# A change to a kernel

A Trainium2 kernel in Tile for eight cores. Each change is traced through the code before it is run; then its result is given, and at the end why.

## The reference

~~~python
import numpy as np
import jax
import jax.numpy as jnp
def _softmax(x, axis=-1):
    return jax.nn.softmax(x, axis=axis)
def _gelu(x):
    return jax.nn.gelu(x, approximate=True)
def _silu(x):
    return jax.nn.silu(x)
def _sigmoid(x):
    return jax.nn.sigmoid(x)
def _layernorm(x, axis=-1, eps=1e-5):
    m = jnp.mean(x, axis=axis, keepdims=True)
    v = jnp.var(x, axis=axis, keepdims=True)
    return (x - m) / jnp.sqrt(v + eps)
def _scatter_add(tgt, idx, src, axis=0):
    return tgt.at[idx].add(src)
def _segment_sum(src, seg, n):
    return jax.ops.segment_sum(src, seg, n)
kernel_name = 'mk_conv_preact_d1_conv_nhwc64_7823ad'
def setup_float32(seed: int = 0):
    np.random.seed(seed)
    _w = jnp.asarray
    def _rec_inputs():
        import jax
        import jax.numpy as jnp
        _gk = jax.random.key(0)
        x = -0.000125 + 0.9999 * jax.random.normal(jax.random.fold_in(_gk, 1), (8, 256, 256, 64), jnp.float32)
        return x
    x = _rec_inputs()
    def _L0_conv_setup():
        import jax, jax.numpy as jnp
        import numpy as np
        N, R, IN_DIM, OUT_DIM, MODE = (8, 256, 64, 64, 32)
        key = jax.random.key(0)
        k_x, k_w0, k_w1, k_rw, k_rb = jax.random.split(key, 5)
        scale = 1.0 / (IN_DIM * OUT_DIM) * np.sqrt(IN_DIM + OUT_DIM)
        return {'x': jax.random.normal(k_x, (N, R, R, IN_DIM), dtype=jnp.float32), 'w0': jax.random.normal(k_w0, (MODE, MODE, IN_DIM, OUT_DIM, 2), dtype=jnp.float32) * scale, 'w1': jax.random.normal(k_w1, (MODE, MODE, IN_DIM, OUT_DIM, 2), dtype=jnp.float32) * scale, 'res_w': jax.random.normal(k_rw, (IN_DIM, OUT_DIM), dtype=jnp.float32) * 0.05, 'res_b': jax.random.normal(k_rb, (OUT_DIM,), dtype=jnp.float32) * 0.05}
    _L0_conv_all = _L0_conv_setup()
    _L0_conv_in = {k: v for k, v in _L0_conv_all.items() if k in ('w0', 'w1', 'res_w', 'res_b', )}
    del _L0_conv_all
    return {
        "x": x,
        "L0_conv_w0": _L0_conv_in["w0"],
        "L0_conv_w1": _L0_conv_in["w1"],
        "L0_conv_res_w": _L0_conv_in["res_w"],
        "L0_conv_res_b": _L0_conv_in["res_b"],
    }
def reference_float32(x, L0_conv_w0, L0_conv_w1, L0_conv_res_w, L0_conv_res_b):
    import jax
    import jax.numpy as jnp
    def _L0_conv_ref(x, w0, w1, res_w, res_b):
        import jax, jax.numpy as jnp
        import numpy as np
        N, R, IN_DIM, OUT_DIM, MODE = (8, 256, 64, 64, 32)
        n, r, _, in_dim = x.shape
        m = w0.shape[0]
        rc = r // 2 + 1
        out_dim = w0.shape[3]
        res = jnp.einsum('nhwi,io->nhwo', x, res_w) + res_b
        xt = jnp.transpose(x, (0, 3, 1, 2))
        x_ft = jnp.fft.rfft2(xt, s=(r, r), norm='ortho')
        blk0 = x_ft[:, :, :m, :m]
        blk1 = x_ft[:, :, r - m:, :m]
        W0 = w0[..., 0] + 1j * w0[..., 1]
        W1 = w1[..., 0] + 1j * w1[..., 1]
        out0 = jnp.einsum('nixy,xyio->noxy', blk0, W0)
        out1 = jnp.einsum('nixy,xyio->noxy', blk1, W1)
        out_ft = jnp.zeros((n, out_dim, r, rc), dtype=out0.dtype)
        out_ft = out_ft.at[:, :, :m, :m].set(out0)
        out_ft = out_ft.at[:, :, r - m:, :m].set(out1)
        y = jnp.fft.irfft2(out_ft, s=(r, r), norm='ortho')
        y = jnp.transpose(y, (0, 2, 3, 1))
        return jax.nn.silu(y + res)
    def _gn(v, G=32, eps=1e-5):
        B_, H_, W_, C_ = v.shape
        g = v.reshape(B_, H_, W_, G, C_ // G)
        m = jnp.mean(g, axis=(1, 2, 4), keepdims=True)
        s = jnp.var(g, axis=(1, 2, 4), keepdims=True)
        return ((g - m) / jnp.sqrt(s + eps)).reshape(v.shape)
    def _ln_c(v, eps=1e-6):
        m = jnp.mean(v, axis=-1, keepdims=True)
        s = jnp.var(v, axis=-1, keepdims=True)
        return (v - m) / jnp.sqrt(s + eps)
    def _ln_t(v, eps=1e-5):
        m = jnp.mean(v, axis=-1, keepdims=True)
        s = jnp.var(v, axis=-1, keepdims=True)
        return (v - m) / jnp.sqrt(s + eps)
    def _to_tokens(v):
        B_, H_, W_, C_ = v.shape
        return v.reshape(B_, H_ * W_, C_)
    def _from_tokens(t, like):
        return t.reshape(like.shape)
    x = x + _L0_conv_ref(_gn(x), L0_conv_w0, L0_conv_w1, L0_conv_res_w, L0_conv_res_b)
    return x
_drawn_inputs = setup_float32
def setup_float32(seed=0):
    import zlib
    import numpy as np
    out = dict(_drawn_inputs(seed))
    spreads = {}
    factors = {'L0_conv_w0': 8.0, 'L0_conv_w1': 8.0}
    for name, (base, spread) in spreads.items():
        noise = np.random.default_rng([zlib.crc32(name.encode()), seed]).standard_normal(out[name].shape)
        drawn = base * np.exp(spread * noise) if base else spread * noise
        out[name] = jnp.asarray(drawn.astype(out[name].dtype))
    for name, factor in factors.items():
        out[name] = (out[name] * factor).astype(out[name].dtype)
    return out
def setup_inputs():
    return {k: jnp.asarray(v).astype(jnp.bfloat16) for k, v in setup_float32(0).items()}
def reference(**inputs):
    out = reference_float32(**{k: v.astype(jnp.float32) for k, v in inputs.items()})
    return jax.tree.map(lambda v: v.astype(jnp.bfloat16), out)
~~~

## The kernel

This version passes the check below.

~~~python
import numpy as np
import ml_dtypes
from concourse import bass, mybir
from concourse.libnrt import PhysicalAddress, get_dma_mask_from_physical, logical_to_physical_core_id
ET = mybir.EngineType
AF = mybir.ActivationFunctionType
OP = mybir.AluOpType
BF = mybir.dt.bfloat16
F32 = mybir.dt.float32
AXES = ("core_a", "core_b", "hbm")
GROUPS = [list(range(8))]
CW = 16
HW = 8
POOLBD = 0b11010100
DVU = ()
NS = 33 * 64
def input_shard_spec():
    return {
        "x": (None, "core_a", None, None),
        "L0_conv_w0": (None, AXES, None, None, None),
        "L0_conv_w1": (None, AXES, None, None, None),
    }
def _consts():
    t = 2 * np.pi / 256
    w = np.arange(256)
    sp = np.zeros((128, 2, 128))
    sq = np.zeros((128, 2, 128))
    for S in range(8):
        for sg in range(2):
            for ri in range(2):
                for y in range(4):
                    m = S * 16 + y * 4 + sg * 2 + ri
                    ph = t * (4 * S + y) * w
                    c, s = np.cos(ph) / 16, np.sin(ph) / 16
                    p = c if ri == 0 else -s
                    if ri == 0:
                        q = -s if sg == 0 else s
                    else:
                        q = -c if sg == 0 else c
                    sp[:, :, m] = p.reshape(2, 128).T
                    sq[:, :, m] = q.reshape(2, 128).T
    grp = np.zeros((2, 32, 2, 4, 32))
    ex = np.zeros((4, 32, 2, 32, 2))
    for g in range(32):
        grp[:, g, :, :, g] = 1
        ex[0, g, :, g, :] = 1
    msk = np.zeros((4, 32, 8, 4))
    for y in range(4):
        msk[y, :, :, y] = 1
    g = np.zeros((8, 2, 4, 2, 2, 256))
    for R in range(8):
        for y in range(4):
            ky = 4 * R + y
            cf = (1 if ky == 0 else 2) / 16
            c, s = cf * np.cos(t * ky * w), cf * np.sin(t * ky * w)
            g[R, 0, y, 0] = c, s
            g[R, 1, y, 0] = -s, c
            g[R, 0, y, 1] = -s, c
            g[R, 1, y, 1] = -c, -s
    g = g.reshape(64, 1024)
    cb = np.concatenate(
        [sp.reshape(128, 256), sq.reshape(128, 256), grp.reshape(128, 128), np.ones((128, 128)), ex.reshape(128, 128),
         np.eye(128), msk.reshape(128, 32), np.concatenate([g, g], 0)], 1)
    cr = np.zeros((8, 128, 66 + 512 + 5 + 32 + 32))
    p = np.arange(128)
    for r in range(8):
        q, j = r // 4, r % 4
        h = 128 * q + p
        k = np.arange(33)
        cr[r, :, 0:33] = np.cos(t * np.outer(h, k)) / 16
        cr[r, :, 33:66] = np.sin(t * np.outer(h, k)) / 16
        m = np.arange(64)
        kx = np.where(m < 32, m, m - 64)
        th = t * np.outer(kx, h)
        gh = np.zeros((2, 64, 2, 2, 128))
        for par in range(2):
            gh[par, :, par, 0] = np.cos(th) / 16
            gh[par, :, par, 1] = -np.sin(th) / 16
        cr[r, :, 66:578] = gh.reshape(128, 512)
        own = np.zeros((4, 8, 4, 5))
        for R in range(8):
            own[0, R, 0, R % 4] = 1
            if R % 4 == j:
                own[0, R, 0, 4] = 1
        cr[r, :, 578:583] = own.reshape(128, 5)
        if r == 0:
            fm = np.zeros((4, 32, 4, 2, 4))
            fm[0, :, :, 0, 0] = -256
            cr[r, :, 583:615] = fm.reshape(128, 32)
            bb = np.zeros((4, 2, 4))
            bb[:, 0, 0] = 256
            cr[r, 0, 615:647] = bb.reshape(32)
    return cb.astype(ml_dtypes.bfloat16), cr.astype(ml_dtypes.bfloat16)
def bcast(ap, dims):
    return bass.AP(ap.tensor, ap.offset, [list(ap.ap[0])] + [list(d) for d in dims])
def kernel(tc, ins, outs):
    nc = tc.nc
    x, out = ins["x"], outs[0]
    w0, w1, resw, resb = ins["L0_conv_w0"], ins["L0_conv_w1"], ins["L0_conv_res_w"], ins["L0_conv_res_b"]
    cb_np, cr_np = _consts()
    cb_d = nc.inline_tensor(cb_np, name="cbtab")
    cr_d = nc.inline_tensor(cr_np, name="crtab")
    NCB, NCR = cb_np.shape[1], cr_np.shape[2]
    pid = nc.sync.partition_id()
    img = pid % 4
    with tc.sbuf_pool(name="sb", bufs=1) as pool, tc.psum_pool(name="ps", bufs=1) as psum:
        cr = pool.tile([128, NCR], BF, name="cr")
        cb = pool.tile([128, NCB], BF, name="cb")
        xt = [pool.tile([128, 256, 64], BF, name=f"xt{b}") for b in range(2)]
        wt = [pool.tile([128, 32, 2, 64, 2], BF, name=f"wt{i}") for i in range(2)]
        rws = pool.tile([128, 2, 64], BF, name="rws")
        rwm = pool.tile([128, 2, 64, 2], BF, name="rwm")
        rw0 = pool.tile([128, 128], BF, name="rw0")
        bia = pool.tile([1, 64], BF, name="bia")
        bi2 = pool.tile([1, 64, 2], BF, name="bi2")
        oin = pool.tile([128, 2, 64, 64], BF, name="oin")
        pw = pool.tile([128, 5], F32, name="pw")
        def loadx(b, i):
            nc.sync.dma_start(out=xt[b][:, i * 64:(i + 1) * 64, :], in_=x[bass.ds(img + 4 * b, 1), :, i * 64:(i + 1) * 64, :].rearrange("a p w c -> p (a w) c"))
        def loadw(i, a):
            wi = (w0, w1)[i].rearrange("x y (h l) o r -> (y h) x (l o r)", l=2)
            nc.sync.dma_start(out=wt[i][:, a * 16:(a + 1) * 16].rearrange("p x l o r -> p x (l o r)"), in_=wi[:, a * 16:(a + 1) * 16])
        def loads1(Ts):
            for dst in (wt[0][0:1, 16, 0, 0, 0:1], wt[1][0:1, 0, 0, 0, 0:1], xt[1][0:1, 0, 0:1]):
                nc.gpsimd.tensor_copy(out=dst, in_=Ts[0:1, 511:512])
            loadw(0, 1)
            loadw(1, 0)
            nc.sync.dma_start(out=rw0[0:64, 0:64], in_=resw[:, :])
            nc.sync.dma_start(out=rw0[64:128, 64:128], in_=resw[:, :])
            for i in range(3):
                loadx(1, i)
        def loads2(osb):
            nc.gpsimd.tensor_copy(out=xt[1][0:1, 192, 0:1], in_=osb[0:1, 1, 63, 39:40])
            loadx(1, 3)
        def loadc(i):
            a, b = ((0, 66), (66, NCR))[i]
            nc.sync.dma_start(out=cr[:, a:b], in_=cr_d[bass.ds(pid, 1), :, a:b].rearrange("a p f -> p (a f)"))
        def loadb(i):
            a, b = ((0, 768), (768, NCB))[i]
            nc.sync.dma_start(out=cb[:, a:b], in_=cb_d[:, a:b])
        loadc(0)
        loadx(0, 0)
        loadx(0, 1)
        loadb(0)
        loadx(0, 2)
        loadx(0, 3)
        nc.gpsimd.memset(rws[:], 0.0)
        nc.gpsimd.memset(rwm[:], 0.0)
        nc.gpsimd.memset(rw0[:], 0.0)
        nc.gpsimd.memset(bi2[:], 0.0)
        nc.gpsimd.memset(pw[:], -0.5)
        loadc(1)
        loadb(1)
        loadw(0, 0)
        loadw(1, 1)
        nc.sync.dma_start(out=rws[0:32], in_=resw.rearrange("(h l) o -> h l o", l=2))
        nc.sync.dma_start(out=bia[:], in_=resb[:].rearrange("(a o) -> a o", a=1))
        c_sp = cb[:, 0:256].rearrange("p (h m) -> p h m", h=2)
        c_sq = cb[:, 256:512].rearrange("p (h m) -> p h m", h=2)
        c_grp = cb[:, 512:640]
        c_ones = cb[:, 640:768]
        c_ex = cb[:, 768:896]
        c_id = cb[:, 896:1024]
        c_msk = cb[:, 1024:1056].rearrange("p (j e) -> p j e", j=4)
        c_g = cb[:, 1056:2080].rearrange("p (a r w) -> p a r w", a=2, r=2)
        c_fh = cr[:, 0:66]
        c_gh = cr[:, 66:578].rearrange("p (a r h) -> p a r h", a=2, r=2)
        c_own = cr[:, 578:583]
        c_fm = cr[:, 583:615].rearrange("p (j e) -> p j e", j=4)
        c_b = cr[0:1, 615:647]
        rwB = [None, None]
        cnt = [0]
        def evac(o, i):
            cnt[0] += 1
            if cnt[0] % 2:
                nc.scalar.copy(out=o, in_=i)
            else:
                nc.vector.tensor_copy(out=o, in_=i)
        def pa():
            return psum.tile([128, 2, 512], F32, name="pa", tag="pa", bufs=2)
        def pb():
            return psum.tile([128, 512], F32, name="pb", tag="pb", bufs=3)
        def fw_sqv(b, i, tag="sqt"):
            X = xt[b]
            sqt = pool.tile([128, 1024], BF, name="sqt", tag=tag, bufs=2)
            xs = X[:, i * 16:(i + 1) * 16, :].rearrange("p w c -> p (w c)")
            nc.vector.tensor_mul(sqt[:], xs, xs)
            return sqt
        def fw_sqm(acc, i, sqt):
            for a in range(8):
                nc.tensor.matmul(acc[:, 0:1], lhsT=sqt[:, a * 128:(a + 1) * 128], rhs=c_ones[:, 0:1], start=(i == 0 and a == 0),
                                 stop=(i == 15 and a == 7))
        def fw_sq(b, acc, i):
            fw_sqm(acc, i, fw_sqv(b, i))
        CG = [(0, 7), (7, 7), (14, 7), (21, 7), (28, 6), (34, 6), (40, 6), (46, 6), (52, 6), (58, 6)]
        def fw_s1(b, B, wh, g, eng=0):
            X = xt[b]
            c0, n = CG[g]
            p = pb()
            for c in range(n):
                nc.tensor.matmul(p[:, c * 66:c * 66 + 66], lhsT=X[:, wh * 128:(wh + 1) * 128, c0 + c], rhs=c_fh, start=True, stop=True)
            o_, i_ = B[:, wh, c0:c0 + n].rearrange("p c k -> p (c k)"), p[:, 0:n * 66]
            if eng == 0:
                nc.scalar.copy(out=o_, in_=i_)
            else:
                nc.vector.tensor_copy(out=o_, in_=i_)
        def fw_s2(B, p, k0, n, whs):
            for wh in whs:
                for pq, st in ((0, c_sp), (33, c_sq)):
                    nc.tensor.matmul(p, lhsT=st[:, wh], rhs=B[:, wh, :, pq + k0:pq + k0 + n].rearrange("p (h l) k -> p k l h", l=2),
                                     start=(wh == 0 and pq == 0), stop=(wh == 1 and pq == 33))
        def fw_stat1(acc):
            sv = pool.tile([128, 2], BF, name="sv", tag="sv", bufs=1)
            nc.vector.tensor_copy(out=sv[:, 0:1], in_=acc[:, 0:1])
            nc.vector.tensor_sub(sv[:, 1:2], acc[:, 0:1], sv[:, 0:1])
            return sv
        def fw_stat2(B, T, sv):
            sm = pb()
            n = 0
            for wh in range(2):
                for l in range(2):
                    nc.tensor.matmul(sm[:, 128:256], lhsT=c_ones, rhs=bcast(B[:, wh, l, 0:1], [[0, 4], [132, 32]]), start=(n == 0), stop=(n == 3))
                    n += 1
            for hl in range(2):
                nc.tensor.matmul(sm[:, 0:128], lhsT=bcast(sv[:, hl:hl + 1], [[0, 128]]), rhs=c_grp, start=(hl == 0), stop=(hl == 1))
            nc.vector.tensor_copy(out=T[:, 0:256], in_=sm[:, 0:256])
            nc.vector.tensor_sub(T[:, 256:512], sm[:, 0:256], T[:, 0:256])
        def newT():
            return pool.tile([128, NS], BF, name="T", tag="T", bufs=1), pool.tile([128, 512], BF, name="Ts", tag="Ts", bufs=1)
        def newB():
            return pool.tile([128, 2, 64, 66], BF, name="B", tag="B", bufs=1)
        def newacc():
            return psum.tile([128, 512], F32, name="acc", tag="acc", bufs=1)
        def warm(n):
            p = pb()
            for _ in range(n):
                nc.tensor.matmul(p[:], lhsT=xt[0][:, 0:2, :].rearrange("p w c -> p (w c)"), rhs=xt[0][:, 0:8, :].rearrange("p w c -> p (w c)"),
                                 start=True, stop=True)
        def forward0():
            B, (T, Ts), acc = newB(), newT(), newacc()
            ta = [pa(), pa()]
            warm(9)
            sqs = {}
            def sv(*ids):
                for i in ids:
                    sqs[i] = fw_sqv(0, i, ("sqt", "xT", "sl")[i % 6 // 2])
            def sm(*ids):
                for i in ids:
                    fw_sqm(acc, i, sqs[i])
            sv(0, 1, 2, 3, 4, 5)
            mids = ({1: (0, 1), 3: (2, 3), 5: (4,), 6: (5,), 8: (6, 7)}, {1: (8, 9), 3: (10, 11), 7: (12, 13), 8: (14,)})
            dves = ({1: (6,), 3: (7,), 5: (8, 9), 6: (10, 11)}, {0: (12, 13), 3: (14,), 6: (15,)})
            for wh in range(2):
                for g in range(10):
                    fw_s1(0, B, wh, g, 1 if g in (2, 5, 8) else 0)
                    sm(*mids[wh].get(g, ()))
                    sv(*dves[wh].get(g, ()))
                    if g in (3, 7):
                        warm(1)
                if wh:
                    sm(15)
                    sv_ = fw_stat1(acc)
                for g in (0, 2, 1, 3):
                    fw_s2(B, ta[g // 2][:, g % 2], g * 8, 8, (wh,))
            p = pb()
            fw_s2(B, p[:, 0:64], 32, 1, (0, 1))
            for h in range(2):
                nc.scalar.copy(out=T[:, h * 512:h * 512 + 512], in_=ta[0][:, h])
                nc.vector.tensor_copy(out=T[:, 1024 + h * 512:1536 + h * 512], in_=ta[1][:, h])
            nc.scalar.copy(out=T[:, 2048:2112], in_=p[:, 0:64])
            fw_stat2(B, Ts, sv_)
            warm(12)
            return T, Ts
        PAT1 = "R (S y r) f -> S (y R r) f"
        PAT2 = "R (S r) f -> S (R r) f"
        def newrc():
            return pool.tile([128, NS], BF, name="rc", tag="rc", bufs=1), pool.tile([128, 512], BF, name="rcs", tag="rcs", bufs=1)
        def a2a1(T, Ts, first):
            rc, rcs = newrc()
            with tc.collective(replica_groups=GROUPS, shared_outs=[rc[:], rcs[:]], sems=2, stream="x") as cc:
                inc = cc.remote_dma_broadcast_einops(rc[:], T[:], remote_sem=cc.sems[0], rearrange=PAT1, sizes={"y": 4})
                inc2 = cc.remote_dma_broadcast_einops(rcs[:], Ts[:], remote_sem=cc.sems[1], rearrange=PAT1, sizes={"y": 4})
                if first:
                    loads1(Ts)
                cc.wait_inc(cc.sems[0], inc, acquire=[rc[:]])
                cc.wait_inc(cc.sems[1], inc2, acquire=[rcs[:]])
            return rc, rcs
        def a2a2(b, osb):
            src = osb[:].rearrange("p a o m -> p (a o m)")
            dst = oin[64 * b:64 * b + 64].rearrange("p a o m -> p (a o m)")
            with tc.collective(replica_groups=GROUPS, shared_outs=[dst], sems=1, stream="x") as cc:
                inc = cc.remote_dma_broadcast_einops(dst, src, remote_sem=cc.sems[0], rearrange=PAT2)
                if b == 0:
                    loads2(osb)
                cc.wait_inc(cc.sems[0], inc, acquire=[dst])
        def mix(b, rc, rcs):
            rT = pool.tile([128, 66, 32], BF, name="rT", tag="T", bufs=1)
            t1 = pool.tile([128, 66, 2, 8], BF, name="t1", tag="sqt", bufs=2)
            dt_ = pool.tile([128, 66, 2, 32], BF, name="dt", tag="dt", bufs=1)
            osb = pool.tile([64, 2, 64, 64], BF, name="osb", tag="B", bufs=1)
            R4 = pool.tile([128, 32], BF, name="R4", tag="R4", bufs=1)
            dm = pool.tile([128, 32], BF, name="dm", tag="dm", bufs=1)
            me = pool.tile([128, 4, 5], F32, name="me", tag="me", bufs=1)
            rs = pool.tile([128, 2], BF, name="rs", tag="rs", bufs=1)
            def tr(h):
                u = slice(0, 34) if h == 0 else slice(34, 66)
                nc.vector.transpose(out=rT[:, u].rearrange("p u f -> p (u f)"), in_=rc[:, u.start * 32:u.stop * 32])
                rv = rT[:, u].rearrange("p u (q j s r) -> p u q j s r", q=2, j=4, s=2)
                for sg in range(2):
                    nc.vector.tensor_add(t1[:, u, sg].rearrange("p u (j r) -> p u j r", j=4), rv[:, :, 0, :, sg], rv[:, :, 1, :, sg])
            def bd(eng, sg, k0):
                u = slice(2 * k0, 2 * k0 + 16)
                eng.tensor_tensor(out=dt_[:, u, sg].rearrange("p u (e y) -> p u e y", y=4), in0=bcast(t1[:, 2 * k0, sg, 0:1], [[16, 16], [1, 8], [0, 4]]),
                                  in1=bcast(R4[:, 0:1], [[0, 16], [4, 8], [1, 4]]), op=OP.mult)
            tr(0)
            yield None
            sp = pb()
            spv = sp[:, 0:10].rearrange("p (t c) -> p t c", t=2)
            for t in range(2):
                for hl in range(2):
                    o = hl * 256 + t * 128
                    nc.tensor.matmul(spv[:, t], lhsT=rcs[:, o:o + 128], rhs=c_own, start=(hl == 0), stop=(hl == 1))
            nc.vector.tensor_scalar(out=me[:, 0], in0=spv[:, 1], scalar1=16.0 / 131072, scalar2=None, op0=OP.mult)
            nc.vector.tensor_mul(me[:, 1], me[:, 0], me[:, 0])
            nc.vector.scalar_tensor_tensor(out=me[:, 1], in0=spv[:, 0], scalar=1.0 / 131072, in1=me[:, 1], op0=OP.mult, op1=OP.subtract)
            nc.vector.tensor_scalar(out=me[:, 1], in0=me[:, 1], scalar1=0.0, scalar2=1e-5, op0=OP.max, op1=OP.add)
            nc.gpsimd.tensor_tensor(out=me[:, 2], in0=me[:, 1], in1=pw[:], op=OP.pow)
            tr(1)
            yield None
            nc.vector.tensor_tensor(out=R4[:].rearrange("p (j e) -> p j e", j=4), in0=c_msk, in1=bcast(me[:, 2, 0:1], [[1, 4], [0, 8]]), op=OP.mult)
            nc.vector.tensor_mul(me[:, 3], me[:, 0], me[:, 2])
            nc.vector.tensor_tensor(out=dm[:].rearrange("p (j e) -> p j e", j=4), in0=c_fm, in1=bcast(me[:, 3, 0:1], [[1, 4], [0, 8]]), op=OP.mult)
            if b == 0:
                nc.gpsimd.tensor_copy(out=rwm[0:32, :, :, 0], in_=rws[0:32])
                nc.gpsimd.tensor_copy(out=bi2[:, :, 0], in_=bia[:])
            def residual():
                nc.vector.tensor_copy(out=rs[:, 0:1], in_=me[:, 2, 4:5])
                nc.vector.tensor_sub(rs[:, 1:2], me[:, 2, 4:5], rs[:, 0:1])
                ps_ = pb()
                for hl in range(2):
                    nc.tensor.matmul(ps_[:, 0:1], lhsT=c_ex, rhs=rs[:, hl:hl + 1], start=(hl == 0), stop=(hl == 1))
                rsc = pool.tile([128, 1], F32, name="rsc", tag="rsc", bufs=1)
                nc.vector.tensor_copy(out=rsc[:], in_=ps_[:, 0:1])
                rb = pool.tile([128, 128], BF, name="rb", tag="rb", bufs=2)
                nc.vector.tensor_scalar(out=rb[:], in0=rw0[:], scalar1=rsc[:, 0:1], scalar2=None, op0=OP.mult)
                rwB[b] = rb
            units, blocks = [], []
            for hf in range(2):
                for sg in range(2):
                    xh = hf if sg == 0 else 1 - hf
                    blk = [xh * 16, xh * 16 + 8] if sg == 0 else [xh * 16 + 8, xh * 16]
                    for x0 in blk:
                        blocks.append((sg, x0))
                    if b == 0:
                        units += [(sg, x0 + d, 4, 0) for x0 in blk for d in (0, 4)]
                    else:
                        units += [(sg, x0 + d, 4, 1 if (sg, x0, d) in DVU else 0) for x0 in blk for d in (0, 4)]
            pbd = POOLBD if b == 0 else 0
            def bdi(i):
                sg, x0 = blocks[i]
                bd(nc.gpsimd if (pbd >> i) & 1 else nc.vector, sg, x0 if sg == 0 else 25 - x0)
            for i in range(8):
                if (pbd >> i) & 1:
                    bdi(i)
            done = [0]
            def bdv(n):
                while done[0] < min(n, 8):
                    if not (pbd >> done[0]) & 1:
                        bdi(done[0])
                    done[0] += 1
            bdv(2)
            if b == 0:
                warm(4)
            else:
                yield None
            for i, (sg, x0, nx, eng) in enumerate(units):
                bdv(blocks.index((sg, x0 // 8 * 8)) + 3)
                p = pb() if nx == 4 else pa()
                pv = p[:] if nx == 4 else p[:].rearrange("p a f -> p (a f)")
                for xi in range(nx):
                    xx = x0 + xi
                    k = xx if sg == 0 else 32 - xx
                    o = pv[0:32, xi * 128:xi * 128 + 128]
                    mm = [(dt_[:, 2 * k + l, sg], wt[sg][:, xx, l].rearrange("p o r -> p (o r)")) for l in range(2)]
                    if sg == 0 and xx == 0:
                        for l in range(2):
                            mm.append((dm[:], wt[0][:, 0, l].rearrange("p o r -> p (o r)")))
                            mm.append((dm[:], rwm[:, l].rearrange("p o r -> p (o r)")))
                        mm.append((c_b, bi2[:].rearrange("p o r -> p (o r)")))
                    for n_, (lh, rh) in enumerate(mm):
                        nc.tensor.matmul(o, lhsT=lh, rhs=rh, start=(n_ == 0), stop=(n_ == len(mm) - 1))
                src = pv[0:32].rearrange("p (x o r) -> p x r o", x=nx, r=2)
                dst = osb[0:32, :, :, sg * 32 + x0:sg * 32 + x0 + nx].rearrange("p r o x -> p x r o")
                if eng == 0:
                    nc.scalar.copy(out=dst, in_=src)
                else:
                    nc.vector.tensor_copy(out=dst, in_=src)
                if i % 2:
                    xa = sg * 32 + x0 // 8 * 8
                    nc.vector.tensor_copy(out=osb[32:64, :, :, xa:xa + 8], in_=osb[0:32, :, :, xa:xa + 8])
                if i == (4 if b else len(units) - 1):
                    residual()
                yield None
            yield osb
        vt, xTt = {}, {}
        def whalf(b, g, h):
            if h == 0:
                vt[b, g] = pool.tile([128, 2, 32, 32], BF, name="V", tag="V", bufs=2)
            V = vt[b, g]
            bp = slice(64 * b, 64 * b + 64)
            for a in range(2):
                o0 = 16 * h + 8 * a
                p = pb()
                for o_ in range(8):
                    op_ = o0 + o_
                    for rw in range(2):
                        nc.tensor.matmul(p[:, o_ * 64:o_ * 64 + 64].rearrange("p (r w) -> p r w", r=2),
                                         lhsT=oin[bp, rw, 2 * op_:2 * op_ + 2].rearrange("p a m -> p (a m)"),
                                         rhs=c_g[bp, rw, :, g * 32:(g + 1) * 32], start=(rw == 0), stop=(rw == 1))
                o_ = V[:, :, :, o0:o0 + 8].rearrange("p r w o -> p o (r w)")
                i_ = p[:].rearrange("p (o f) -> p o f", o=8)
                if a == 0:
                    nc.scalar.copy(out=o_, in_=i_)
                else:
                    nc.vector.tensor_copy(out=o_, in_=i_)
        def xpose(b, j):
            X = xt[b]
            w0_ = j * CW
            tp = psum.tile([128, 8, 128], BF, name="tp", tag="pb", bufs=3)
            for a in range(8):
                nc.tensor.transpose(tp[:, a], X[:, w0_ + 2 * a:w0_ + 2 * a + 2, :].rearrange("p w c -> p (w c)"), c_id)
            xT = pool.tile([128, 8, 128], BF, name="xT", tag="xT", bufs=2)
            nc.vector.tensor_copy(out=xT[:], in_=tp[:])
            xTt[b, j] = xT
        def hpart(b, j, p, wa, nw):
            V, xT = vt[b, j // 2], xTt[b, j]
            wl = (j * CW + wa) % 32
            pv = p.rearrange("p (w o r) -> p w o r", w=nw, r=2)
            for par in range(2):
                for ri in range(2):
                    nc.tensor.matmul(pv[:, :, :, par], lhsT=c_gh[:, par, ri], rhs=V[:, ri, wl:wl + nw, :],
                                     start=(par == 0 and ri == 0), stop=False, skip_group_check=True)
            for e in range(nw // 2):
                nc.tensor.matmul(p[:, e * 128:(e + 1) * 128], lhsT=xT[:, wa // 2 + e], rhs=rwB[b][:], start=False, stop=(e == nw // 2 - 1), skip_group_check=True)
        def hinv(b, j):
            p = pa()
            for a in range(2):
                hpart(b, j, p[:, a], 8 * a, 8)
            return p
        def silu1(p, nw):
            sl = pool.tile([128, CW * 64], BF, name="sl", tag="sl", bufs=2)
            nc.scalar.activation(out=sl[:, 0:nw * 64], in_=p, func=AF.Silu)
            return sl
        def silu(p, w0_, nw):
            sl = pool.tile([128, CW * 64], BF, name="sl", tag="sl", bufs=2)
            nc.scalar.activation(out=sl[:, 0:nw * 64], in_=p[:].rearrange("p a f -> p (a f)")[:, w0_ * 64:(w0_ + nw) * 64], func=AF.Silu)
            return sl
        nr = [0]
        def rnd(b, w0_, nw, sl, so):
            FW = nw * 64
            rv = pool.tile([128, 8, HW * 64], BF, name="rv", tag="rv", bufs=4)[:, :, 0:FW]
            nc.vector.tensor_add(rv[:, 0], sl[:, so * 64:so * 64 + FW], xt[b][:, w0_:w0_ + nw, :].rearrange("p w c -> p (w c)"))
            nr[0] += 1
            with tc.collective(replica_groups=GROUPS, shared_outs=[rv[:, 1:8]], sems=1, stream=f"r{nr[0] % 3}", alternate_barrier_sems=True) as cc:
                for arm in tc.SwitchCoreId([ET.Pool, ET.SP], n=128):
                    r = arm.logical % 8
                    me = arm.pa
                    tgt = PhysicalAddress.from_phys(logical_to_physical_core_id(arm.logical - r))
                    if r:
                        cc.remote_dma(rv[:, 2 * (r % 4) + r // 4], rv[:, 0], remote_sem=cc.sems[0], pid=tgt.pnc, routing_id=tgt.rid,
                                      dma_engine_mask=get_dma_mask_from_physical(me.phys, tgt.phys))
                    else:
                        cc.wait_entry_barrier(synchronizes=[rv[:, 1:8]])
                        tot = 0
                        for s in range(1, 8):
                            tot += bin(get_dma_mask_from_physical(logical_to_physical_core_id(arm.logical + s), me.phys)).count("1")
                        cc.wait_inc(cc.sems[0], tot, acquire=[rv[:, 1:8]])
                        ov = out.rearrange("(b j) (q p) w c -> b p (j q) (w c)", b=2, q=2)[b][:, :, w0_ * 64:(w0_ + nw) * 64]
                        nc.sync.dma_start(out=ov, in_=rv)
        NR = 256 // CW
        def batch1():
            B, (T, Ts), acc = newB(), newT(), newacc()
            g = 0
            for j in range(8):
                sq = [fw_sqv(1, 2 * j), fw_sqv(1, 2 * j + 1)]
                yield None
                for _ in range(3):
                    if g < 20:
                        fw_s1(1, B, g // 10, g % 10)
                        g += 1
                for i in range(2):
                    fw_sqm(acc, 2 * j + i, sq[i])
                if j == 7:
                    for k0 in range(0, 33, 8):
                        n = min(8, 33 - k0)
                        p = pb()
                        fw_s2(B, p[:, 0:n * 64], k0, n, (0, 1))
                        evac(T[:, k0 * 64:(k0 + n) * 64], p[:, 0:n * 64])
                    fw_stat2(B, Ts, fw_stat1(acc))
                    rc1 = a2a1(T, Ts, False)
                yield None
            m = mix(1, *rc1)
            for j in range(8, 14):
                yield None
                for _ in range((0, 2, 4, 4, 4, 6)[j - 8]):
                    o1 = next(m)
                if j == 13:
                    a2a2(1, o1)
                yield None
        def nxt(b, j):
            j += 1
            return (b, j) if j < NR else (b + 1, 0)
        with tc.manual_schedule(engines={ET.PE, ET.Activation, ET.DVE}):
            tw = pool.tile([1, 2], F32, name="tw")
            nc.vector.memset(tw[:], 0.0)
            nc.scalar.activation(out=tw[:, 0:1], in_=tw[:, 1:2], func=AF.Silu)
            rc = a2a1(*forward0(), True)
            for osb in mix(0, *rc):
                pass
            a2a2(0, osb)
            xpose(0, 0)
            xpose(0, 1)
            warm(14)
            whalf(0, 0, 0)
            whalf(0, 0, 1)
            g1 = batch1()
            warm(2)
            for b in range(2):
                for j in range(NR):
                    w0_ = j * CW
                    if b == 0:
                        next(g1, None)
                    if (b, j) == (0, 0):
                        p = pb()
                        hpart(0, 0, p[:, 0:256], 0, 4)
                        sl = silu1(p[:, 0:256], 4)
                        rnd(b, w0_, 4, sl, 0)
                        p = pa()
                        hpart(0, 0, p[:, 0, 256:512], 4, 4)
                        hpart(0, 0, p[:, 1], 8, 8)
                        sl = silu(p, 4, 12)
                        rnd(b, w0_ + 4, 4, sl, 0)
                        rnd(b, w0_ + 8, 8, sl, 4)
                        pn = hinv(0, 1)
                        xpose(0, 2)
                    else:
                        if j + 1 < NR:
                            pn = hinv(b, j + 1)
                        nb, nj = nxt(*nxt(b, j)) if (b, j) != (1, NR - 1) else (2, 0)
                        if nb < 2:
                            xpose(nb, nj)
                        sl = silu(p, 0, 16)
                        rnd(b, w0_, 8, sl, 0)
                        rnd(b, w0_ + 8, 8, sl, 8)
                    if j == 0:
                        whalf(b, 1, 0)
                    if j < NR - 3:
                        whalf(b, (j + 1) // 2 + 1, (j + 1) % 2)
                    if b == 0:
                        next(g1, None)
                    if (b, j) == (0, NR - 1):
                        assert next(g1, "end") == "end"
                        whalf(1, 0, 0)
                        whalf(1, 0, 1)
                        pn = hinv(1, 0)
                    p = pn
~~~

## The check

Each version is built for the chip and then run in the instruction-level simulator with its race detector on. The run must end, and the outputs must be finite and agree with the reference within bounds. A version can fail by a data race, a semaphore race, a deadlock, NaN or inf, wrong values, a read of memory that it has not written, or a refusal by the build. The simulator fills memory that was never written with NaN and refuses most reads of bytes that still belong to an earlier tile. Tile gives a tile its slot at its first write; tiles of one tag take their slots in the order in which the code first writes them, while other ready work may be reordered; a deadlock over slots is found when the kernel is built.

## Change 1, to the kernel above

~~~diff
--- before.py
+++ after.py
@@ -12,7 +12,7 @@
 CW = 16
 HW = 8
 POOLBD = 0b11010100
-DVU = ()
+DVU = ((1, 24, 4), (1, 16, 4), (0, 24, 0), (1, 8, 4))
 NS = 33 * 64
 def input_shard_spec():
     return {
@@ -122,7 +122,7 @@
             nc.sync.dma_start(out=wt[i][:, a * 16:(a + 1) * 16].rearrange("p x l o r -> p x (l o r)"), in_=wi[:, a * 16:(a + 1) * 16])
         def loads1(Ts):
             for dst in (wt[0][0:1, 16, 0, 0, 0:1], wt[1][0:1, 0, 0, 0, 0:1], xt[1][0:1, 0, 0:1]):
-                nc.gpsimd.tensor_copy(out=dst, in_=Ts[0:1, 511:512])
+                nc.gpsimd.tensor_copy(out=dst, in_=Ts[0:1, 2111:2112])
             loadw(0, 1)
             loadw(1, 0)
             nc.sync.dma_start(out=rw0[0:64, 0:64], in_=resw[:, :])
@@ -225,21 +225,23 @@
                 nc.tensor.matmul(sm[:, 0:128], lhsT=bcast(sv[:, hl:hl + 1], [[0, 128]]), rhs=c_grp, start=(hl == 0), stop=(hl == 1))
             nc.vector.tensor_copy(out=T[:, 0:256], in_=sm[:, 0:256])
             nc.vector.tensor_sub(T[:, 256:512], sm[:, 0:256], T[:, 0:256])
+        def prep():
+            nc.gpsimd.tensor_copy(out=rwm[0:32, :, :, 0], in_=rws[0:32])
+            nc.gpsimd.tensor_copy(out=bi2[:, :, 0], in_=bia[:])
         def newT():
             return pool.tile([128, NS], BF, name="T", tag="T", bufs=1), pool.tile([128, 512], BF, name="Ts", tag="Ts", bufs=1)
         def newB():
             return pool.tile([128, 2, 64, 66], BF, name="B", tag="B", bufs=1)
         def newacc():
             return psum.tile([128, 512], F32, name="acc", tag="acc", bufs=1)
-        def warm(n):
-            p = pb()
+        def warm(n, d):
             for _ in range(n):
-                nc.tensor.matmul(p[:], lhsT=xt[0][:, 0:2, :].rearrange("p w c -> p (w c)"), rhs=xt[0][:, 0:8, :].rearrange("p w c -> p (w c)"),
-                                 start=True, stop=True)
+                nc.tensor.matmul(d[:, 8:512], lhsT=xt[0][:, 0:2, :].rearrange("p w c -> p (w c)"),
+                                 rhs=xt[0][:, 0:8, :].rearrange("p w c -> p (w c)")[:, 8:512], start=True, stop=True, skip_group_check=True)
         def forward0():
             B, (T, Ts), acc = newB(), newT(), newacc()
             ta = [pa(), pa()]
-            warm(9)
+            warm(9, acc)
             sqs = {}
             def sv(*ids):
                 for i in ids:
@@ -255,21 +257,22 @@
                     fw_s1(0, B, wh, g, 1 if g in (2, 5, 8) else 0)
                     sm(*mids[wh].get(g, ()))
                     sv(*dves[wh].get(g, ()))
-                    if g in (3, 7):
-                        warm(1)
+                    if g in (2, 4, 7):
+                        warm(1, acc)
                 if wh:
                     sm(15)
                     sv_ = fw_stat1(acc)
                 for g in (0, 2, 1, 3):
                     fw_s2(B, ta[g // 2][:, g % 2], g * 8, 8, (wh,))
+                    if wh and g == 2:
+                        fw_stat2(B, Ts, sv_)
             p = pb()
             fw_s2(B, p[:, 0:64], 32, 1, (0, 1))
             for h in range(2):
                 nc.scalar.copy(out=T[:, h * 512:h * 512 + 512], in_=ta[0][:, h])
                 nc.vector.tensor_copy(out=T[:, 1024 + h * 512:1536 + h * 512], in_=ta[1][:, h])
             nc.scalar.copy(out=T[:, 2048:2112], in_=p[:, 0:64])
-            fw_stat2(B, Ts, sv_)
-            warm(12)
+            warm(12, newacc())
             return T, Ts
         PAT1 = "R (S y r) f -> S (y R r) f"
         PAT2 = "R (S r) f -> S (R r) f"
@@ -278,12 +281,12 @@
         def a2a1(T, Ts, first):
             rc, rcs = newrc()
             with tc.collective(replica_groups=GROUPS, shared_outs=[rc[:], rcs[:]], sems=2, stream="x") as cc:
+                inc2 = cc.remote_dma_broadcast_einops(rcs[:], Ts[:], remote_sem=cc.sems[1], rearrange=PAT1, sizes={"y": 4})
                 inc = cc.remote_dma_broadcast_einops(rc[:], T[:], remote_sem=cc.sems[0], rearrange=PAT1, sizes={"y": 4})
-                inc2 = cc.remote_dma_broadcast_einops(rcs[:], Ts[:], remote_sem=cc.sems[1], rearrange=PAT1, sizes={"y": 4})
                 if first:
-                    loads1(Ts)
+                    loads1(T)
+                cc.wait_inc(cc.sems[1], inc2, acquire=[rcs[:]])
                 cc.wait_inc(cc.sems[0], inc, acquire=[rc[:]])
-                cc.wait_inc(cc.sems[1], inc2, acquire=[rcs[:]])
             return rc, rcs
         def a2a2(b, osb):
             src = osb[:].rearrange("p a o m -> p (a o m)")
@@ -312,8 +315,6 @@
                 u = slice(2 * k0, 2 * k0 + 16)
                 eng.tensor_tensor(out=dt_[:, u, sg].rearrange("p u (e y) -> p u e y", y=4), in0=bcast(t1[:, 2 * k0, sg, 0:1], [[16, 16], [1, 8], [0, 4]]),
                                   in1=bcast(R4[:, 0:1], [[0, 16], [4, 8], [1, 4]]), op=OP.mult)
-            tr(0)
-            yield None
             sp = pb()
             spv = sp[:, 0:10].rearrange("p (t c) -> p t c", t=2)
             for t in range(2):
@@ -325,14 +326,13 @@
             nc.vector.scalar_tensor_tensor(out=me[:, 1], in0=spv[:, 0], scalar=1.0 / 131072, in1=me[:, 1], op0=OP.mult, op1=OP.subtract)
             nc.vector.tensor_scalar(out=me[:, 1], in0=me[:, 1], scalar1=0.0, scalar2=1e-5, op0=OP.max, op1=OP.add)
             nc.gpsimd.tensor_tensor(out=me[:, 2], in0=me[:, 1], in1=pw[:], op=OP.pow)
-            tr(1)
+            if b == 0:
+                warm(10, newacc())
+            tr(0)
             yield None
             nc.vector.tensor_tensor(out=R4[:].rearrange("p (j e) -> p j e", j=4), in0=c_msk, in1=bcast(me[:, 2, 0:1], [[1, 4], [0, 8]]), op=OP.mult)
             nc.vector.tensor_mul(me[:, 3], me[:, 0], me[:, 2])
             nc.vector.tensor_tensor(out=dm[:].rearrange("p (j e) -> p j e", j=4), in0=c_fm, in1=bcast(me[:, 3, 0:1], [[1, 4], [0, 8]]), op=OP.mult)
-            if b == 0:
-                nc.gpsimd.tensor_copy(out=rwm[0:32, :, :, 0], in_=rws[0:32])
-                nc.gpsimd.tensor_copy(out=bi2[:, :, 0], in_=bia[:])
             def residual():
                 nc.vector.tensor_copy(out=rs[:, 0:1], in_=me[:, 2, 4:5])
                 nc.vector.tensor_sub(rs[:, 1:2], me[:, 2, 4:5], rs[:, 0:1])
@@ -352,16 +352,13 @@
                     for x0 in blk:
                         blocks.append((sg, x0))
                     if b == 0:
+                        units += [(sg, x0 + d, 4, 1 if (sg, x0, d) in DVU else 0) for x0 in blk for d in (0, 4)]
+                    else:
                         units += [(sg, x0 + d, 4, 0) for x0 in blk for d in (0, 4)]
-                    else:
-                        units += [(sg, x0 + d, 4, 1 if (sg, x0, d) in DVU else 0) for x0 in blk for d in (0, 4)]
             pbd = POOLBD if b == 0 else 0
             def bdi(i):
                 sg, x0 = blocks[i]
                 bd(nc.gpsimd if (pbd >> i) & 1 else nc.vector, sg, x0 if sg == 0 else 25 - x0)
-            for i in range(8):
-                if (pbd >> i) & 1:
-                    bdi(i)
             done = [0]
             def bdv(n):
                 while done[0] < min(n, 8):
@@ -369,10 +366,13 @@
                         bdi(done[0])
                     done[0] += 1
             bdv(2)
-            if b == 0:
-                warm(4)
-            else:
-                yield None
+            if pbd & 4:
+                bdi(2)
+            tr(1)
+            for i in range(3, 8):
+                if (pbd >> i) & 1:
+                    bdi(i)
+            yield None
             for i, (sg, x0, nx, eng) in enumerate(units):
                 bdv(blocks.index((sg, x0 // 8 * 8)) + 3)
                 p = pb() if nx == 4 else pa()
@@ -502,7 +502,7 @@
             m = mix(1, *rc1)
             for j in range(8, 14):
                 yield None
-                for _ in range((0, 2, 4, 4, 4, 6)[j - 8]):
+                for _ in range((0, 1, 4, 4, 4, 6)[j - 8]):
                     o1 = next(m)
                 if j == 13:
                     a2a2(1, o1)
@@ -514,17 +514,18 @@
             tw = pool.tile([1, 2], F32, name="tw")
             nc.vector.memset(tw[:], 0.0)
             nc.scalar.activation(out=tw[:, 0:1], in_=tw[:, 1:2], func=AF.Silu)
+            prep()
             rc = a2a1(*forward0(), True)
             for osb in mix(0, *rc):
                 pass
             a2a2(0, osb)
             xpose(0, 0)
             xpose(0, 1)
-            warm(14)
+            warm(14, newacc())
             whalf(0, 0, 0)
             whalf(0, 0, 1)
             g1 = batch1()
-            warm(2)
+            warm(2, newacc())
             for b in range(2):
                 for j in range(NR):
                     w0_ = j * CW
~~~

### Trace

1. The hunks, in order:
   - `DVU` gets four entries.
   - `loads1` reads column 2111 instead of 511.
   - `prep()` takes over the `rwm`/`bi2` copies.
   - `warm(n, d)` writes `d[:, 8:512]` of a given bank, no longer a fresh `pb()` tile.
   - `forward0` warms into `acc` 9 times up front and once at g = 2, 4, 7; `fw_stat2` moves into the `fw_s2` loop; `warm(12, newacc())` ends it.
   - `a2a1` sends and waits for `rcs` first, and calls `loads1(T)`.
   - `mix` computes statistics first, then `warm(10, newacc())`, `tr(0)`, a yield, `bdv(2)`, block 2, `tr(1)`, the other Pool blocks, a yield.
   - `DVU` applies to b = 0.
   - `batch1` trip counts change 2 to 1.
   - The driver calls `prep()` and warms into `newacc()`.

2. `DVU`. Units are (sg, x0+d, 4, eng), but the test is on `(sg, x0, d)`, so (1,24,4) marks unit (1,28) and (0,24,0) marks (0,24). These evacuate with `nc.vector.tensor_copy` from PSUM fp32 to SBUF bf16, one PSUM input. It is legal, and the destination bytes match the scalar copy's. Closed.

3. `loads1(T)`: T is `[128, 2112]`, so 2111 is its last column. It is written by `nc.scalar.copy(out=T[:, 2048:2112], ...)`. The Pool copies only gate the loads, whose DMAs overwrite the same destination elements. The read is in bounds and of written bytes.

4. `prep()`: who writes `rws` and `bia` before this? `memset(rws)` and the `rws[0:32]` DMA are traced earlier, as is the `bia` DMA. `rwm` and `bi2` are zeroed by Pool memsets earlier. All are tracked tiles, so the copies wait for those DMAs. Pool holds no work behind the copies that those loads need. Closed.

5. `warm` shapes: `lhsT` is 2·64 = 128 columns, so the output covers 128 partitions, all four quadrants. `rhs` is 512 columns cut to 8:512, giving 504, matching `d[:, 8:512]`. It stays in one 2 KiB bank. Each has `start=True` and `skip_group_check=True`.

6. `acc` is `[128, 512]` fp32, exactly one bank. `fw_sqm` accumulates in `acc[:, 0:1]` with `start=(i == 0 and a == 0)` and all 127 later matmuls `start=False`. Does column separation, 0 against 8:512, protect the running sum from a warm matmul in between? The data bytes are disjoint. The Trainium skill's PSUM page says that a first matmul clears the written bits of the whole 2 KiB bank on every quadrant it writes, not the addressed columns only, and that a later matmul without the flag overwrites where the bit is clear.

7. Run wh = 0. The nine warms come first; g = 1 does `sm(0, 1)`: i=0, a=0 starts and the remaining 15 matmuls add, so column 0 holds chunks 0 and 1. At g = 2, `warm(1, acc)` clears the bank's bits and sets them on 8:512 only. At g = 3, `sm(2, 3)` has start False, finds column 0 clear and overwrites. Chunks 0 and 1 are gone. At g = 4 another warm, then g = 5 `sm(4)` overwrites chunks 2 and 3. After g = 6 `sm(5)`, the warm at g = 7 clears again and g = 8 `sm(6, 7)` overwrites.

8. Run wh = 1. g = 1 `sm(8, 9)` still adds to 6, 7; g = 2 warms; g = 3 `sm(10, 11)` overwrites; g = 4 warms; g = 7 does `sm(12, 13)` and then warms. g = 8 `sm(14)` overwrites, and `sm(15)` adds. So `fw_stat1` reads the squares of chunks 14 and 15 only, 2 of 16.

9. Could scheduling move the warms away? The block is under `manual_schedule` with PE listed, and TensorE matmuls start and complete in program order by the Trainium skill's TensorE page. The interleaving holds as written. Does `start=True` really clear beyond its own output? `hpart` in the unchanged code depends on that: par = 0, ri = 0 starts on even-parity columns, and the par = 1 matmuls with start False must overwrite the other columns of the reused bank.

10. The effect: batch 0's square sum is about 1/8 of the true one. `me[:, 1]` becomes about 0.125 minus a tiny squared mean, still positive, so the power -0.5 is finite, about 2.83 against 1. `R4`, `dm` and `rs` all scale by it, so the spectral and residual paths of batch 0 are about 2.8 times too large before SiLU. That is finite and far off. Batch 1 calls no warm inside its accumulation.

11. `fw_stat2` at wh = 1, g = 2: it reads B columns l = 0, 1, k = 0 for both halves, all written after g = 9, and `sv_` exists by then. It takes its own `pb` slot, freed by its vector reads. Closed.

12. `acc` slot, bufs = 1: each `newacc()` tile is written by warms, by `fw_sqm` or by both, and the one in `batch1` is first written after `warm(2, newacc())`. The earlier `acc` is last read in `fw_stat1`, before the `warm(12, ...)` tile. No cycle of slots.

13. `a2a1`: `sems[1]` still pairs with `inc2` and `rcs`, `sems[0]` with `inc` and `rc`. Both waits stay with their `acquire`. Only the order moved.

14. `mix` ranges: `tr(0)` fills u 0:34. Blocks 0 and 1 use 0:16 and 16:32; block 2 is (1,24), k0 = 1, u 2:18. All are inside. Block 4 (k0 = 16, u 32:48) is issued after `tr(1)`. Mask 0b11010100 holds bits 2, 4, 6, 7, and each block is issued once. R4 is written before `bdv(2)`.

15. Yields for b = 1: 1 + 1 + 16 + 1 = 19, and 0+1+4+4+4+6 = 19, so `o1` is `osb` at j = 13.

16. The weighing. The one fault is the bit clear in `acc`'s bank, certain on every schedule. The group check is skipped on the warms, so a complaint from it is only a small possibility. The forecast is finite, wrong values in batch 0.

Verdict before the run: it gives wrong values (chance of passing: 5 in 100).

### Result

The version gave wrong values.

~~~text
AssertionError: relative error 3.416649e-01 > 2e-2
assert 0.3416649302166171 < 0.02
~~~

## Trying a fix

Steps 6 to 8 found it: the relative error 3.416649e-01 against 2e-2 fits batch 0 scaled from the squares of chunks 14 and 15 only. The repair must stop the three in-loop `warm(1, acc)` calls clearing column 0's written bit, while still warming without a `pb()` slot.

~~~diff
--- before.py
+++ after.py
@@ -235,8 +235,8 @@
         def newacc():
             return psum.tile([128, 512], F32, name="acc", tag="acc", bufs=1)
-        def warm(n, d):
+        def warm(n, d, st=True):
             for _ in range(n):
                 nc.tensor.matmul(d[:, 8:512], lhsT=xt[0][:, 0:2, :].rearrange("p w c -> p (w c)"),
-                                 rhs=xt[0][:, 0:8, :].rearrange("p w c -> p (w c)")[:, 8:512], start=True, stop=True, skip_group_check=True)
+                                 rhs=xt[0][:, 0:8, :].rearrange("p w c -> p (w c)")[:, 8:512], start=st, stop=True, skip_group_check=True)
         def forward0():
             B, (T, Ts), acc = newB(), newT(), newacc()
@@ -259,5 +259,5 @@
                     sv(*dves[wh].get(g, ()))
                     if g in (2, 4, 7):
-                        warm(1, acc)
+                            warm(1, acc, False)
                 if wh:
                     sm(15)
~~~

With `start=False`, each in-loop warm leaves column 0's bit set, so all 128 `fw_sqm` matmuls form one sum. The first such warm finds 8:512 cleared by `fw_sqm`'s start and overwrites; five later ones add finite values that nobody reads. No bank or slot is added. The remaining risks are a group check that dislikes the interleaving, though the warms skip it, and a second fault hidden behind the wrong values. Both look small. Chance of passing: 90 in 100.

The patched version passed the check.

The run confirms that with `start=False` on the in-loop warms the outputs agree within bounds; the patched version was not run on a chip. It cures the fault, and the warms stay at g = 2, 4, 7 in `acc`'s bank without a `pb()` tile. "three in-loop `warm(1, acc)` calls" miscounts: one printed call runs at three g in each of two halves, six times. The line `if g in (2, 4, 7):` is not edited, and the deeper indent of the call under it changes nothing.

## Why change 1 failed

The rule comes from the Trainium skill's PSUM page: a matmul that opens a group clears the written bits of its whole 2 KiB bank on every quadrant it writes, and a later matmul without that flag overwrites where the bit is clear.

In the first kernel the warms inside the sum, at g = 3 and 7, were safe because `p = pb()` gave them another bank. A trn2 chip would be harmed too, by that page's measurements.

The trace in hindsight. Steps 6 to 8 decided it and hold. Recounted, 16 · 8 = 128 matmuls give 127 without `start`, and the warms at g = 2, 4, 7 fall as written. Step 9 closed the escape through reordering, and its `hpart` argument holds.

The failing run settles step 16's doubt about a refusal: that version was built and ran to the comparison. The patched version's pass bears on the rest of the change: steps 12 and 15, on the slots and on the 19 yields against 19 trips, met no failure there either, and no second fault showed. Step 10's factor of about 2.83 and its placing in batch 0 were computed, not shown by a run.

To carry over. When filler matmuls move into a PSUM bank that holds an open accumulation, compare banks and quadrants, not columns alone: check whether any of them carries `start=True` between the group's first matmul and its last. A filler without that flag still needs columns apart from the sum's, as 8:512 are from 0 here.
